# A change to a kernel

A Trainium2 kernel in raw Bass. Each change is traced through the code before it is run; then its result is given, and at the end why.

## The inputs

The reference program's inputs, by name, type and shape:

~~~text
x: float32 [6250, 128]
src: int32 [100000]
dst: int32 [100000]
edge_attr_16: float32 [100000, 16]
edge_attr_64: float32 [100000, 64]
edge_type_16: int32 [100000]
edge_weight: float32 [100000]
node_vec: float32 [6250]
L0_gnn_W_rel: float32 [3, 16, 128, 128]
L0_gnn_b_rel: float32 [3, 128]
L0_gnn_W_loop: float32 [3, 128, 128]
L0_gnn_W_gat: float32 [3, 128, 128]
L0_gnn_attn_l: float32 [3, 4, 32]
L0_gnn_attn_r: float32 [3, 4, 32]
L0_gnn_b_gat: float32 [3, 128]
L0_gnn_W_fuse: float32 [256, 128]
L0_gnn_b_fuse: float32 [128]
L0_gnn_W_gate: float32 [129, 128]
L0_gnn_b_gate: float32 [128]
L1_gnn_W1: float32 [128, 128]
L1_gnn_b1: float32 [128]
L1_gnn_g1: float32 [128]
L1_gnn_bt1: float32 [128]
L1_gnn_We1: float32 [256, 128]
L1_gnn_be1: float32 [128]
L1_gnn_We2: float32 [128, 1]
L1_gnn_be2: float32 [1]
L1_gnn_Wn1: float32 [128, 128]
L1_gnn_bn1: float32 [128]
L1_gnn_Wn2: float32 [128, 1]
L1_gnn_bn2: float32 [1]
L1_gnn_Wg: float32 [256, 128]
L1_gnn_bg: float32 [128]
L1_gnn_g2: float32 [128]
L1_gnn_bt2: float32 [128]
L2_gnn_W_lin: float32 [128, 128]
L2_gnn_W_edge: float32 [128, 16]
L2_gnn_att_src: float32 [1, 4, 32]
L2_gnn_att_dst: float32 [1, 4, 32]
L2_gnn_att_edge: float32 [1, 4, 32]
L2_gnn_bias: float32 [128]
L2_gnn_ln_gamma: float32 [128]
L2_gnn_ln_beta: float32 [128]
L3_gnn_Wt: float32 [1, 64]
L3_gnn_bt: float32 [64]
L3_gnn_Wq1: float32 [128, 128]
L3_gnn_bq1: float32 [128]
L3_gnn_Wk1: float32 [128, 128]
L3_gnn_bk1: float32 [128]
L3_gnn_Wv1: float32 [128, 128]
L3_gnn_bv1: float32 [128]
L3_gnn_We1: float32 [128, 128]
L3_gnn_Wskip1: float32 [128, 128]
L3_gnn_bskip1: float32 [128]
L3_gnn_Wq2: float32 [128, 128]
L3_gnn_bq2: float32 [128]
L3_gnn_Wk2: float32 [128, 128]
L3_gnn_bk2: float32 [128]
L3_gnn_Wv2: float32 [128, 128]
L3_gnn_bv2: float32 [128]
L3_gnn_We2: float32 [128, 128]
L3_gnn_Wskip2: float32 [128, 128]
L3_gnn_bskip2: float32 [128]
~~~

## The kernel

This version passes the check below. Parts that the changes do not touch are left out, as marked.

~~~python
from contextlib import ExitStack
import concourse.bass as bass
from concourse import mybir
F32 = mybir.dt.float32
BF16 = mybir.dt.bfloat16
I32 = mybir.dt.int32
U32 = mybir.dt.uint32
ALU = mybir.AluOpType
ACT = mybir.ActivationFunctionType
AX = mybir.AxisListType.X
P = 128
NODES, EDGES, D = 6250, 100000, 128
RELS, HEADS, DH = 16, 4, 32
# ... lines 14 to 23 left out
GPS = 4
ST = GPS * GT
NGROUPS = (EDGES + NBINS * (GE - 1)) // GE
NSUPER = -(-NGROUPS // GPS)
NGROUPS = NSUPER * GPS
# ... lines 29 to 31 left out
RING = 4
# ... lines 33 to 40 left out
    def __init__(self, engine, sem, start=0):
        self.engine, self.sem, self.start, self.n = engine, sem, start, 0
# ... lines 43 to 64 left out
    engine.nop(nofuse=True)
# ... lines 66 to 97 left out
        before = list(self.g.seen)
# ... lines 99 to 152 left out
def attention_sources(g, name, inp, w_z, flip_w, w_src, w_dst, layer=None):
    a, nc = g.a, g.nc
    rel = layer is not None
# ... lines 156 to 734 left out
def superblock_pairs(engine, step):
    step((0, 0), None)
    for s in range(RING):
        step(after((0, s)), (0, s))
    full = (NSUPER - 1) // RING
    with engine.Fori(1, full) as q:
        for s in range(RING):
            step(after((q, s)), (q, s))
    for s in range(NSUPER - 1 - RING * full):
        step(after((full, s)), (full, s))
    step(None, (full, NSUPER - 1 - RING * full))
def number(qs):
    return qs[0] * RING + qs[1]
def after(qs):
    return (qs[0] + (qs[1] + 1) // RING, (qs[1] + 1) % RING)
def tiles_of(u):
    return bass.ds(u * ST, ST)
def load_bin(engine, g, u, k):
    return engine.value_load(g.bin_row[0:1, bass.ds(u * GPS + k, 1)], min_val=0, max_val=NBINS - 1)
def load_bins(engine, g, u):
    return [load_bin(engine, g, u, k) for k in range(GPS)]
def make_onehot(v, g, u, onehot, onehot_made, place1=None):
    place1 = g.place1[:, :] if place1 is None else place1
    v.tensor_tensor(onehot[:, :, :], place1.unsqueeze(1).to_broadcast([P, ST, P]),
                    g.places[:, tiles_of(u)].unsqueeze(2).to_broadcast([P, ST, P]), ALU.is_equal
                    ).then_inc(onehot_made, 1)
def gather_rows(pool, g, table, index, ring, rows, ring_kept, sums_made, gathered):
# ... lines 762 to 764 left out
    def one(q, s, more=True):
        u = q * TURN + s
        hold(pool, sums_made, GPS * (u - R + 1))
# ... lines 768 to 785 left out
def attention_edges(g, name, table, index, scored_edges=False, conv=None):
# ... lines 787 to 789 left out
    A0 = 0 if conv is None and not scored_edges else Z
    ACC0 = D - Z + A0
    with Pass(g, name) as p:
# ... lines 793 to 796 left out
        onehot = [p.buffer(f"onehot{s}", (P, ST, P)) for s in range(RING)]
        if conv is None:
# ... lines 799 to 813 left out
        (ring_kept, onehot_made, onehot_flipped, flipped_kept, dst_spread, score_made, score_turned, rising_made, top_made,
         fall_made, top_turned, arg_made, weight_made, weight_kept, rate_made, sums_scaled, rows_weighted, sums_made, sums_taken,
         chain, cleared) = (p.semaphore(n) for n in (
             "ring_kept", "onehot_made", "onehot_flipped", "flipped_kept", "dst_spread", "score_made", "score_turned",
# ... lines 818 to 820 left out
        if conv is not None:
# ... lines 822 to 829 left out
        place_b, weight_b = g.bank[2][:, P:2 * P], g.bank[2][:, 2 * P:2 * P + ST * HEADS]
# ... lines 831 to 836 left out
        with nc.Block() as block:
# ... lines 838 to 841 left out
            def _(sp):
                if conv is not None:
                    sp.dma_start(w_e[:, :], a[f"L3_gnn_We{conv}"]).then_inc(w_in, 16)
                def load(q, s):
                    u = q * 2 + s
                    if conv is not None:
# ... lines 848 to 861 left out
            def _(pe):
                if conv is not None:
                    pe.wait_ge(w_in, 16)
                def flip_onehot(n):
                    u, s = number(n), n[1]
                    hold(pe, flipped_kept, u)
                    if conv is None:
# ... lines 869 to 871 left out
                    else:
                        pe.wait_ge(onehot_made, u + 1)
                        hold(pe, half_taken, 2 * u)
                        for j in range(ST):
                            ins = pe.transpose(flip_b[:, j * P:(j + 1) * P], onehot[s][:, j, :], g.ident[:, :])
                    ins.then_inc(onehot_flipped, 1)
                def spread_dst(n, bins):
                    u, s = number(n), n[1] % 2
                    pe.wait_ge(flipped_kept, u + 1)
                    hold(pe, score_made, u)
                    for j in range(ST):
                        ins = pe.matmul(dst_b[:, j * 3 * HEADS:(j + 1) * 3 * HEADS], flippedT[s][:, j, :],
                                        dst_parts(g)[:, bass.ds(bins[j // GT], 1), 0:3 * HEADS]
                                        .rearrange("p b c -> p (b c)"), start=True, stop=True)
                    ins.then_inc(dst_spread, 1)
                def spread_half(n, half, bins):
                    u, s = number(n), n[1] % 2
# ... lines 889 to 892 left out
                    for j in range(ST // 2):
                        tile = half * (ST // 2) + j
                        pe.matmul(flip_b[:, j * P:(j + 1) * P], flippedT[s][:, tile, :],
                                  g.dst[:, bass.ds(bins[tile // GT], 1), :].rearrange("p b c -> p (b c)"),
# ... lines 897 to 900 left out
                def turn_scores(n):
                    u, s = number(n), n[1] % 2
# ... lines 903 to 907 left out
                def turn_top(m):
                    u, s = number(m), m[1] % 2
                    pe.wait_ge(fall_made, u + 1)
                    hold(pe, arg_made, u)
                    hold(pe, rate_made, u)
                    park(pe)
                    for j in range(ST):
                        pe.transpose(top_b[:, j * HEADS:(j + 1) * HEADS], top[s][:, j * P:(j + 1) * P],
                                     g.ident[0:HEADS, 0:HEADS])
                    pe.matmul(fall_b, fall[:, 0:1].to_broadcast([HEADS, P]), g.ident[0:HEADS, 0:HEADS],
                              start=True, stop=True).then_inc(top_turned, 1)
                def sum_group(o, k):
                    u, s = number(o), o[1]
                    if k == 0:
                        pe.wait_ge(rows_weighted, u + 1)
                        pe.wait_ge(weight_kept, u + 1)
                        hold(pe, sums_taken, GPS * u)
                    if k == 3:
                        pe.wait_ge(sums_taken, GPS * u + 1)
                    for j in range(k * GT, (k + 1) * GT):
                        ins = pe.matmul(sum_b[k % 3], onehot[s][:, j, :], rows[s][:, j, A0:W],
                                        start=j == k * GT, stop=j == (k + 1) * GT - 1)
                    ins.then_inc(sums_made, 1)
                def step(n, m, o):
                    bins = []
                    if o:
                        for k in range(GPS - 1):
                            sum_group(o, k)
                    if n:
                        flip_onehot(n)
                        bins += [load_bin(pe, g, number(n), k) for k in range(GPS)]
                    if o:
                        sum_group(o, 3)
                    if n and conv is None:
                        spread_dst(n, bins)
                    if n and conv is not None:
                        spread_half(n, 0, bins)
                    if m:
                        turn_top(m)
                    if n and conv is not None:
                        spread_half(n, 1, bins)
                    if n:
                        turn_scores(n)
                superblocks(pe, step)
            @block.scalar
            def _(act):
                def narrow_ahead(n):
                    act.wait_ge(onehot_made, number(n) + 1)
                    hold(act, onehot_flipped, number(n))
                    act.activation(narrow[:, :, :].rearrange("p t c -> p (t c)"),
                                   onehot[n[1]][:, :, :].rearrange("p t c -> p (t c)"), ACT.Copy
                                   ).then_inc(narrow_made, 1)
                def step(n, m, o):
                    if n:
                        u, s = number(n), n[1] % 2
                        act.wait_ge(onehot_flipped, u + 1)
                        if conv is None:
                            hold(act, dst_spread, u - 1)
                        else:
                            hold(act, half_ready, 2 * (u - 1))
                        act.activation(flippedT[s][:, :, :].rearrange("p t c -> p (t c)"),
                                       narrow_b[:, :] if conv is None else flip_b[:, :], ACT.Copy).then_inc(flipped_kept, 1)
                    if m:
                        u, s = number(m), m[1]
                        act.wait_ge(top_turned, u + 1)
                        hold(act, sums_scaled, u - 1)
                        act.activation(rate[s % 2][:, :], fall_b, ACT.Exp).then_inc(rate_made, 1)
                        act.wait_ge(arg_made, u + 1)
                        hold(act, rows_weighted, u)
                        act.activation(weight_b, arg[:, :, :].rearrange("p t h -> p (t h)"), ACT.Exp).then_inc(weight_made, 1)
                        act.activation(zrows(s)[:, :, :, DH], arg[:, :, :], ACT.Exp).then_inc(weight_kept, 1)
                    if n and conv is None:
                        narrow_ahead(after(n))
                if conv is None:
                    narrow_ahead((0, 0))
                superblocks(act, step)
            @block.vector
            def _(v):
                v.memset(top[1][:, :], 0.0).then_inc(cleared, 1)
                v.tensor_copy(place_b, g.place1[:, :]).then_inc(cleared, 1)
                v.wait_ge(cleared, 2)
                LA = 3 if scored_edges else 2
                LB = 0
                LC = 1
                def onehot_ahead(n):
                    hold(v, sums_made, GPS * (number(n) - RING + 1))
                    make_onehot(v, g, number(n), onehot[n[1]], onehot_made, place_b)
                def convolve_half(n, half, c):
                    u, s = number(n), n[1]
                    if half == 0:
                        v.wait_ge(gathered[s], seen[s] + 16 * ST * (n[0] + 1))
                    tiles = slice(half * (ST // 2), (half + 1) * (ST // 2))
                    v.wait_ge(half_ready, 2 * u + half + 1)
                    e = flip_b[:, 512:1024].rearrange("p (t c) -> p t c", c=D)
                    qd = flip_b[:, 0:512].rearrange("p (t c) -> p t c", c=D)
                    kr = rows[s][:, tiles, 0:D]
                    zr = zrows(s)[:, tiles, :, 0:DH]
                    v.tensor_tensor(zr, zr, e.rearrange("p t (h c) -> p t h c", h=HEADS), ALU.add)
                    c.link(v.tensor_tensor(kr, kr, e, ALU.add))
                    v.tensor_tensor(kr, kr, qd, ALU.mult).then_inc(half_taken, 1)
                def scan_up(m):
                    u, s = number(m), m[1] % 2
                    v.wait_ge(score_turned, u + 1)
                    v.wait_ge(fresh_in[s], loads(m))
                    v.tensor_tensor_scan(score_b[0:HEADS, :], fresh[s][:, 0:SLOTS_SB], score_b[0:HEADS, :],
                                         top[1 - s][:, SLOTS_SB - 1:SLOTS_SB], ALU.add, ALU.max).then_inc(rising_made, 1)
                def scan_down(m):
                    u, s = number(m), m[1] % 2
                    hold(v, top_turned, u - 1)
                    v.wait_ge(rising_made, u + 1)
                    v.tensor_tensor_scan(top[s][:, ::-1], fresh[s][:, SLOTS_SB:0:-1], score_b[0:HEADS, ::-1], -BIG,
                                         ALU.add, ALU.max).then_inc(top_made, 1)
                def find_fall(m):
                    u, s = number(m), m[1] % 2
                    v.wait_ge(top_made, u + 1)
                    hold(v, top_turned, u)
                    v.tensor_scalar(fall[:, :], top[1 - s][:, SLOTS_SB - 1:SLOTS_SB], top[s][:, 0:1], 0.0,
                                    ALU.subtract, ALU.min).then_inc(fall_made, 1)
                def subtract_top(m):
                    u, s = number(m), m[1]
                    v.wait_ge(rate_made, u + 1)
                    hold(v, weight_kept, u)
                    v.tensor_tensor(arg[:, :, :].rearrange("p t h -> p (t h)"),
                                    score[s % 2][:, :, :].rearrange("p t h -> p (t h)"), top_b, ALU.subtract
                                    ).then_inc(arg_made, 1)
                def make_score(n, c):
                    u, s = number(n), n[1]
                    sc = score[s % 2][:, :, :]
                    if conv is not None:
                        v.wait_ge(half_taken, 2 * u + 2)
                        v.tensor_reduce(sc, rows[s][:, :, 0:D].rearrange("p t (h c) -> p t h c", h=HEADS), AX, ALU.add
                                        ).then_inc(score_made, 1)
                        return
                    v.wait_ge(gathered[s], seen[s] + 16 * ST * (n[0] + 1))
                    v.wait_ge(dst_spread, u + 1)
                    c.link(v.tensor_reduce(spread[:, :, :].rearrange("p t h -> p (t h)"),
                                           dst_b.rearrange("p (b k) -> p b k", k=3), AX, ALU.add))
                    c.link(v.tensor_tensor(sc, zrows(s)[:, :, :, DH], spread[:, :, :], ALU.add))
                    if scored_edges:
                        c.link(v.tensor_tensor(sc, sc, g.edge_score[:, tiles_of(u), :], ALU.add))
                    v.scalar_tensor_tensor(sc, sc, 0.2, sc, ALU.mult, ALU.max).then_inc(score_made, 1)
                def weigh_rows(m):
                    u, s = number(m), m[1]
                    v.wait_ge(weight_made, u + 1)
                    zr = zrows(s)[:, :, :, 0:DH]
                    v.tensor_tensor(zr, zr, weight_t.unsqueeze(3).to_broadcast([P, ST, HEADS, DH]), ALU.mult
                                    ).then_inc(rows_weighted, 1)
                def scale_sums(o, c, bins):
                    u, s = number(o), o[1] % 2
                    az = g.acc[:, bass.ds(bins[0], 1), D:D + ZW].rearrange("p b (h z) -> p (b h) z", h=HEADS)
                    v.wait_ge(rate_made, u + 1)
                    c.link(v.scalar_tensor_tensor(factor[:, :], rate[s][:, :], g.hot[:, bass.ds(u, 1)],
                                                  g.cold[:, bass.ds(u, 1)].to_broadcast([P, HEADS]), ALU.mult, ALU.add))
                    hold(v, sums_taken, GPS * u)
                    v.tensor_tensor(az, az, factor[:, :].unsqueeze(2).to_broadcast([P, HEADS, HZ]), ALU.mult
                                    ).then_inc(sums_scaled, 1)
                def add_sums(o, k, bins):
                    u = number(o)
                    v.wait_ge(sums_made, GPS * u + k + 1)
                    if k == 0:
                        v.wait_ge(sums_scaled, u + 1)
                    hold(v, sums_taken, GPS * u + k)
                    part = g.acc[:, bass.ds(bins[k], 1), ACC0:D + ZW].rearrange("p b c -> p (b c)")
                    v.tensor_tensor(part, part, sum_b[k % 3], ALU.add).then_inc(sums_taken, 1)
                def step(n, m, o):
                    if o is None:
                        start = LA if m else 0
                    else:
                        start = 2 * LA + LB + number(o) * (LA + LB + LC)
                        if m is None:
                            start -= LA
                    c = Chain(v, chain, start)
# ... lines 1080 to 1091 stand in the diff
                    if o:
                        add_sums(o, 2, bins)
                    if n and conv is not None:
                        convolve_half(n, 0, c)
                    if m and conv is not None:
# ... lines 1097 to 1109 stand in the diff
                        if o:
                            add_sums(o, 3, bins)
                        if m:
                            weigh_rows(m)
                        if n:
                            onehot_ahead(after(n))
                    assert c.n == (LA if n else 0) + (LB if m else 0) + (LC if o else 0)
                onehot_ahead((0, 0))
                superblocks(v, step)
def plain_sums(g):
    return g.acc[:, :, :].rearrange("p b c -> p (b c)")[:, 0:NBINS * D].rearrange("p (b c) -> p b c", c=D)
def gated_edges(g):
    a, nc = g.a, g.nc
    W = 2 * D + 1
    with Pass(g, "edges1") as p:
        ring = p.buffer("ring", (P, 2 * RING * ST), U32)
        sums = plain_sums(g)
        spare = g.acc[:, :, :].rearrange("p b c -> p (b c)")[:, NBINS * D:]
        rows = [spare[:, s * ST * W:(s + 1) * ST * W].rearrange("p (t c) -> p t c", c=W) for s in range(RING - 1)]
        rows.append(p.buffer("rows3", (P, ST, W))[:, :, :])
        onehot = [p.buffer(f"onehot{s}", (P, ST, P)) for s in range(RING)]
        flippedT = p.buffer("onehotT", (P, ST, P))
        we2, be2 = p.buffer("we2", (P, D)), p.buffer("be2", (P, 1))
        dot, gate = p.buffer("dot", (P, ST)), p.buffer("gate", (P, ST))
        wt, bt = p.buffer("wt", (P, 64)), p.buffer("bt", (P, 64))
        feat = [p.buffer(f"feat{s}", (P, ST, P)) for s in range(2)]
        rel, half_pi = p.buffer("rel", (P, ST)), p.buffer("half_pi", (P, 1))
        room = g.edge_score[:, :, :].rearrange("p t h -> p (t h)")
        featT = room[:, 0:2 * ST * P].rearrange("p (s c) -> p s c", s=2)
        turns, angle = (room[:, at:at + ST * 64].rearrange("p (t k) -> p t k", t=ST)
                        for at in (2 * ST * P, 2 * ST * P + ST * 64))
        gathered, seen = g.gathered, p.gathers_before()
        message_in = [p.semaphore(f"message_in{s}") for s in range(2)]
        feat_out = [p.semaphore(f"feat_out{s}") for s in range(2)]
        (ring_kept, onehot_made, onehot_flipped, flipped_kept, dst_spread, dot_made, gate_made, rows_weighted,
         sums_made, sums_taken, chain, loaded, angle_made, cos_made, feat_flipped, featT_kept) = (
             p.semaphore(n) for n in (
                 "ring_kept", "onehot_made", "onehot_flipped", "flipped_kept", "dst_spread", "dot_made", "gate_made",
                 "rows_weighted", "sums_made", "sums_taken", "chain", "weights_in", "angle_made", "cos_made",
                 "feat_flipped", "featT_kept"))
        flip_b, dst_b, feat_b, sum_b = g.bank[0], g.bank[1], g.bank[2], [g.bank[3][:, 0:D], g.bank[3][:, 512:512 + D]]
        rec = g.rec.rearrange("(t p) r -> p t r", p=P)
        with nc.Block() as block:
            @block.gpsimd
            def _(pool):
                gather_rows(pool, g, g.table1, g.src_idx, ring, rows, ring_kept,
                            sums_made, gathered)
            @block.sync
            def _(sp):
                load_row(sp, we2, a["L1_gnn_We2"].rearrange("k o -> (o k)"), loaded)
                load_row(sp, be2, a["L1_gnn_be2"], loaded)
                load_row(sp, wt, a["L3_gnn_Wt"].rearrange("o k -> (o k)"), loaded)
                load_row(sp, bt, a["L3_gnn_bt"], loaded)
                def load(q, s):
                    u = q * 2 + s
                    hold(sp, feat_flipped, u - 1)
                    park(sp)
                    sp.dma_start(feat[s][:, :, 64:128], rec[:, bass.ds(u * ST, ST), 0:64]).then_inc(message_in[s], 16)
                def store(q, s):
                    u = q * 2 + s
                    sp.wait_ge(featT_kept, u + 1)
                    park(sp)
                    sp.dma_start(g.edge_feat[:, bass.ds(u * (ST * P), ST * P)], featT[:, s, :]
                                 ).then_inc(feat_out[s], 16)
                load(0, 0)
                load(0, 1)
                store(0, 0)
                with sp.Fori(0, NSUPER // 2 - 1) as q:
                    load(q + 1, 0)
                    store(q, 1)
                    load(q + 1, 1)
                    store(q + 1, 0)
                store(NSUPER // 2 - 1, 1)
                for s in range(2):
                    sp.wait_ge(feat_out[s], 16 * NSUPER // 2)
            @block.tensor
            def _(pe):
                def step(n, o):
                    if n:
                        u, s = number(n), n[1] % 2
                        bins = [load_bin(pe, g, u, 0)]
                        pe.wait_ge(onehot_made, u + 1)
                        hold(pe, flipped_kept, u)
                        for j in range(ST):
                            ins = pe.transpose(flip_b[:, j * P:(j + 1) * P], onehot[n[1]][:, j, :], g.ident[:, :])
                        ins.then_inc(onehot_flipped, 1)
                        bins.append(load_bin(pe, g, u, 1))
                    if o:
                        sum_group(o, 0)
                    if n:
                        bins.append(load_bin(pe, g, u, 2))
                    if o:
                        sum_group(o, 1)
                    if n:
                        bins.append(load_bin(pe, g, u, 3))
                    if n:
                        pe.wait_ge(flipped_kept, u + 1)
                        hold(pe, dot_made, u)
                        for j in range(ST):
                            ins = pe.matmul(dst_b[:, j * P:(j + 1) * P], flippedT[:, j, :],
                                            g.dst[:, bass.ds(bins[j // GT], 1), :].rearrange("p b c -> p (b c)"),
# ... lines 1211 to 1223 left out
                def sum_group(o, k):
                    u, s = number(o), o[1]
                    if k == 0:
                        pe.wait_ge(rows_weighted, u + 1)
                    hold(pe, sums_taken, GPS * u + k - 1)
                    for j in range(k * GT, (k + 1) * GT):
                        ins = pe.matmul(sum_b[k % 2], onehot[s][:, j, :], rows[s][:, j, 0:D],
# ... lines 1231 to 1234 left out
            def _(act):
                act.wait_ge(loaded, 64)
                act.wait_ge(chain, 1)
                def step(n, o):
                    if not n:
                        return
                    u, s = number(n), n[1] % 2
# ... lines 1242 to 1257 left out
            def _(v):
# ... lines 1259 to 1263 left out
                def ahead(n):
                    hold(v, sums_made, GPS * (number(n) - RING + 1))
                    make_onehot(v, g, number(n), onehot[n[1]], onehot_made)
                def take(o, k, bins):
                    u = number(o)
                    v.wait_ge(sums_made, GPS * u + k + 1)
                    acc = sums[:, bass.ds(bins[k], 1), :].rearrange("p b c -> p (b c)")
                    v.tensor_tensor(acc, acc, sum_b[k % 2], ALU.add).then_inc(sums_taken, 1)
                    v.wait_ge(sums_taken, GPS * u + k + 1)
                def step(n, o):
                    if o:
                        u, s = number(o), o[1]
# ... lines 1276 to 1279 left out
                        bins = load_bins(v, g, u)
                    if n:
                        u, s = number(n), n[1]
# ... lines 1283 to 1291 left out
                    if o:
                        take(o, 0, bins)
# ... lines 1294 to 1299 left out
                    if o:
                        take(o, 1, bins)
# ... lines 1302 to 1309 left out
                    if o:
                        take(o, 2, bins)
# ... lines 1312 to 1316 left out
                    if o:
                        take(o, 3, bins)
                    if n:
                        ahead(after(n))
# ... lines 1321 to 1325 left out
def program(nc, a, out):
    ctx = ExitStack()
    with ctx:
# ... lines 1329 to 1336 left out
        bank = [ctx.enter_context(nc.psum_tensor(f"bank{i}", [P, 1024], F32)) for i in range(4)]
# ... lines 1338 to 1352 left out
        before = sb("before", [P, P])
# ... lines 1354 to 1403 left out
        with ExitStack() as ph:
# ... lines 1405 to 1419 left out
            gnum = tb("gnum", [110, GPS])
            gcmp = tb("gcmp", [110, GPS, NBINS])
            gbin, gbin_i = tb("gbin", [110, GPS]), tb("gbin_i", [110, GPS], I32)
            gnum_i = tb("gnum_i", [110, GPS], I32)
# ... lines 1424 to 1450 left out
            with nc.Block() as block:
# ... lines 1452 to 1479 left out
                def _(pool):
                    pool.iota(gnum_i[:, :], [[1, GPS]], base=0, channel_multiplier=GPS).then_inc(gnum_made, 1)
# ... lines 1482 to 1489 left out
                def _(v):
# ... lines 1491 to 1526 left out
                    c.link(v.tensor_tensor(gcmp[:, :, :], last[0:110, :].unsqueeze(1).to_broadcast([110, GPS, NBINS]),
                                           gnum[:, :].unsqueeze(2).to_broadcast([110, GPS, NBINS]), ALU.is_le))
# ... lines 1529 to 1767 left out
        with ExitStack() as ph:
# ... lines 1769 to 1772 left out
            bins, bins_before = tb("bins", [NSUPER, GPS], I32), tb("bins_before", [NSUPER, GPS], I32)
            new, new_bin = tb("new", [NSUPER, SLOTS_SB]), tb("new_bin", [NSUPER, GPS])
# ... lines 1775 to 1781 left out
            with nc.Block() as block:
                @block.sync
                def _(sp):
# ... lines 1785 to 1787 left out
                    sp.dma_start(bins[:, :], bins_d[1:NGROUPS + 1].bitcast(I32).rearrange("(p g) -> p g", p=NSUPER)
# ... lines 1789 to 1819 left out
                def _(v):
# ... lines 1821 to 1825 left out
                    c.link(v.tensor_tensor(new_bin[:, :], bins[:, :], bins_before[:, :], ALU.not_equal))
                    at = new[:, :].rearrange("p (k q) -> p k q", k=GPS)[:, :, 0]
# ... lines 1828 to 1835 left out
        g.nc, g.a, g.out, g.sem, g.bank, g.rec, g.edge_feat = nc, a, out, sem, bank, rec, edge_feat
# ... lines 1837 to 1858 left out
        attention_edges(g, "edges31", table3, src_idx, conv=1)
        conv_close(g, last=False)
        conv_sources(g, 2, h)
        attention_edges(g, "edges32", table3, src_idx, conv=2)
# ... lines 1863 to 1885 left out
~~~

## The check

Each version is built for the chip and then run in the instruction-level simulator with its race detector on. The run must end, and the outputs must be finite and agree with the reference within bounds. A version can fail by a data race, a semaphore race, a deadlock, NaN or inf, wrong values, a read of memory that it has not written, or a refusal by the build. The simulator fills memory that was never written with NaN and refuses most reads of bytes that still belong to an earlier tile.

## Change 1, to the kernel above

~~~diff
--- before.py
+++ after.py
@@ -1080,12 +1080,13 @@
                     if m:
                         scan_up(m)
                     if o:
-                        bins = load_bins(v, g, number(o))
+                        bins = [load_bin(v, g, number(o), k) for k in range(2)]
                         scale_sums(o, c, bins)
                         add_sums(o, 0, bins)
                     if m:
                         scan_down(m)
                     if o:
+                        bins += [load_bin(v, g, number(o), k) for k in range(2, GPS)]
                         add_sums(o, 1, bins)
                     if m:
                         find_fall(m)
@@ -1097,13 +1098,13 @@
                         subtract_top(m)
                     if o and conv is not None:
                         add_sums(o, 3, bins)
-                    if m and conv is not None:
-                        weigh_rows(m)
                     if n and conv is not None:
                         onehot_ahead(after(n))
                         convolve_half(n, 1, c)
                     if n:
                         make_score(n, c)
+                    if m and conv is not None:
+                        weigh_rows(m)
                     if conv is None:
                         if m:
                             subtract_top(m)
~~~

### Trace

1. The diff, hunk by hunk.
   - Hunk 1a, vector `step`: `load_bins` becomes `load_bin` for k = 0, 1. It touches `g.bin_row` reads, register values and `bins`.
   - Hunk 1b: k = 2, 3 are loaded after `scan_down(m)`, before `add_sums(o, 1, bins)`.
   - Hunk 2: for `conv is not None`, `weigh_rows(m)` moves from before `onehot_ahead(after(n))` to after `make_score(n, c)`. It touches `zrows(s)`, `weight_t`, the wait on `weight_made`, the increment of `rows_weighted`, and where both stand relative to reads of `place_b` and `flip_b`.

2. Are the bins ready for every use? `scale_sums(o, c, bins)` reads `bins[0]`, and `add_sums(o, 0, bins)` reads `bins[0]`. The list then grows to four, and `add_sums` with k = 1, 2, 3 reads `bins[1]`, `bins[2]`, `bins[3]`. Each load indexes `u * GPS + k`; for u = 0 that gives 0, 1 and then 2, 3, the same words as `load_bins`. Both extensions stand under `if o`. Closed by `bins += [... range(2, GPS)]` ahead of the k = 1 call.

3. Can the later `rows_weighted` close a wait cycle? The start count `2 * LA + LB + number(o) * (...)` puts o two behind n, and m one behind. Take n = 2, m = 1, o = 0.
   - PE enters with `sum_group(0, 0)`, waiting for `rows_weighted >= 1`. That comes from `weigh_rows` for m = 0 at the end of the vector step with n = 1, which does not need PE's n = 2 step.
   - ACT holds `rows_weighted >= 1` before writing weights for m = 1; the same increment meets it.
   - In this step `make_score(2)` waits for `half_taken >= 6`, made by `convolve_half(2, 0)` and `(2, 1)`. None of the printed waits on that route asks for `rows_weighted >= 2`. The waits inside `spread_half` are left out, but its later order on PE is before `turn_scores`.
   - `weigh_rows(1)` waits for `weight_made >= 2`, which needs `arg_made >= 2` from `subtract_top(1)`, still earlier in the vector step.
   - The final step with m present and n absent still runs `weigh_rows(m)`.
   No cycle shows in the printed lines.

4. Do the counts of `Chain` shift? `weigh_rows` has no `c.link`, and `LB = 0`. The assertion on `c.n` is unaffected. `make_score` in the conv branch returns without a link too.

5. Does the moved multiply conflict with rows written in between? `weigh_rows(m)` uses slot `m[1]`, while `convolve_half(n, 1)` and `make_score(n)` use slot `n[1]`. With RING = 4 and adjacent numbers these differ. The release of slot m to PE still passes through `rows_weighted`. Closed by `s = n[1]` against `s = m[1]`.

6. What else did the wait in `weigh_rows` order? The allocation is
   `place_b, weight_b = g.bank[2][:, P:2 * P], g.bank[2][:, 2 * P:2 * P + ST * HEADS]`.
   With `flip_b` holding ST tiles of 128 in 1024 columns, ST = 8. `place_b` is columns 128 to 255, bytes 512 to 1023; `weight_b` is columns 256 to 287, bytes 1024 to 1151. The Trainium skill's page on PSUM gives 2 KiB per bank, so both lie in one bank, on the same partitions.
   ACT writes there: `act.activation(weight_b, ..., ACT.Exp).then_inc(weight_made, 1)`, after `arg_made >= u + 1`.
   The vector engine reads there: `make_onehot(v, g, number(n), onehot[n[1]], onehot_made, place_b)`.

7. Is that pair ordered before the change? With n = 1, m = 0: `subtract_top(0)` raises `arg_made` to 1, ACT writes `weight_b`, and `weigh_rows(0)` executes `v.wait_ge(weight_made, 1)` before `onehot_ahead` of 2 reads `place_b`. The wait closes it. The `conv is None` branch keeps that order too.

8. And after the change? With n = 1, m = 0 the vector queue runs `subtract_top(0)`, then `onehot_ahead` of 2. Its only wait is `hold(v, sums_made, GPS * (2 - 4 + 1))`, a negative threshold. ACT, released by `arg_made`, may be writing `weight_b` while the vector engine reads `place_b`.
   In a middle trip, n = 6, m = 5, o = 4: `add_sums(o, 3)` waits for `sums_made >= 20`, and `onehot_ahead` of 7 holds for 16. PE issues those sums before `turn_top(5)`; they imply nothing about ACT's write for m = 5. The earlier `rate_made` wait covers only the ACT instructions before it. Nothing printed orders the two.
   The same skill page says that two engines on one bank and quadrant collide even at disjoint columns, a ScalarE write against a VectorE read included.

9. Does the reverse direction add a fault? `weight_t` is defined on a left-out line. The next ACT write of `weight_b` holds `rows_weighted`, so it follows the moved multiply. Only the window before `weight_made` is open.

10. Forecast: the index loads and wait chains hold, but moving `weigh_rows` removes the sole wait between ACT's `weight_b` write and the vector read of `place_b` in one PSUM bank. It opens in `edges31`, at the first step having both n and m, and recurs every trip. Nothing printed orders the two accesses, so the race detector should report a PSUM bank conflict before any value is compared.

Verdict before the run: it fails with a data race (chance of passing: 5 in 100).

### Result

The version failed with a data race.

~~~text
PsumBankConflict: PSUM bank conflict (core 0): Activation WRITE(bank2) and the earlier DVE READ(bank2) both use PSUM bank 4, partitions 0-31, and nothing orders them: the earlier instruction is DVE instruction #11997 and engine Activation is only synchronized with DVE instructions through #11996.
Prior Instruction I-26258 : DVE TensorTensor out=[dt.float32@edges31_onehot2_set:[[1024, 128], [1, 1024]]] in=[dt.float32@bank2_set+128:[[1024, 128], [0, 8], [1, 128]], dt.float32@places_set+16:[[888, 128], [1, 8], [0, 128]]] op=AluOpType.is_equal  update:S[edges31_onehot_made]++1
Current Instruction I-26100 : ACT Activation wait:S[edges31_arg_made]>=1 out=[dt.float32@bank2_set+256:[[1024, 128], [1, 32]]] in=[dt.float32@edges31_arg_set:[[32, 128], [1, 32]], 0, 1, 0] func=ActivationFunctionType.Exp  update:S[edges31_weight_made]++1
~~~

## Trying a fix

Step 8 found it: DVE #11997 builds `onehot2` from `place_b` while ACT, released by `arg_made` >= 1 and synchronized only through #11996, writes `weight_b`, also in PSUM bank 4. A `weight_made` wait before `onehot_ahead` restores the order and leaves `weigh_rows` late.

~~~diff
--- before.py
+++ after.py
@@ -1100,4 +1100,6 @@
                         add_sums(o, 3, bins)
                     if n and conv is not None:
+                        if m:
+                            v.wait_ge(weight_made, number(m) + 1)
                         onehot_ahead(after(n))
                         convolve_half(n, 1, c)
~~~

The read of `place_b` now follows ACT's write for m, and the next such write needs a later `arg_made`. ACT's write asks only for `arg_made` and the previous step's `rows_weighted`, so no cycle opens. The later `weight_t` read precedes the next `find_fall`, which gates `turn_top`. A hidden conflict with `turn_scores`, now free to overlap `weigh_rows`, would need its left-out output to share bank 4, which is unlikely. Chance of passing: 91 in 100.

The patched version passed the check.

The pass confirms that the added wait closes the reported pair in the simulator; the patched version was not run on a chip. It cures the fault. The late `weigh_rows` and the split loads stay, but `onehot_ahead`, `convolve_half(n, 1, c)` and `make_score` again follow ACT's weight write. ACT's queue also puts waits on `onehot_flipped`, `half_ready`, `top_turned` and `sums_scaled` ahead of that write, but the vector engine has already waited for `rate_made` in `subtract_top(m)`, so they are met by then and open no cycle. The doubt about `turn_scores` rested on left-out lines.

## Why change 1 failed

The rule comes from the PSUM page of the Trainium skill: accesses of two different engines to one bank and quadrant have to be ordered, even at disjoint columns. In the passing kernel `weigh_rows(m)` stood in front of `onehot_ahead`, and its `v.wait_ge(weight_made, u + 1)` also protected the read of `place_b`.

A chip is exposed too: that page measured a ScalarE write with a VectorE read raising `PSUM_COLLISION` and corrupting reads when they overlap.

The trace in hindsight. Step 8 decided it, with step 6's column arithmetic: it named the exact pair of accesses and the step, n = 1, m = 0, before the run. Recounts hold: -4 for the first hold, 16 and 20 in the middle trip, 6 for `half_taken`. ST = 8, inferred in step 6, is confirmed by the operand shapes. Step 3 rested partly on the left-out waits in `spread_half`. The patched version keeps the late `weigh_rows` and the split loads, so its pass bears out steps 2 and 3 within the simulator. Step 9 left `weight_t` undefined; no second fault showed.

To carry over. When a block containing a wait is moved past another access on the same engine, list every PSUM tensor sharing a bank and a 32-partition quadrant with what that wait covered, and check that the access now ahead of it is still ordered against the other engine, disjoint columns included.
